# A change to a kernel

A Trainium2 kernel in raw Bass. Each change is traced through the code before it is run; then its result is given, and at the end why.

## The inputs

From the reference program:

~~~python
kernel_name = 'mk_adaln_d1_jaxref_r4_bde05e'
_drawn_inputs = setup_inputs
def setup_inputs(seed: int=0):
    np.random.seed(seed)
    _w = jnp.asarray
    def _L0_attn_setup():
        import jax, jax.numpy as jnp
        import numpy as np
        ROPE_THETA = 10000.0
        def _apply_rope(x, theta=ROPE_THETA):
            L, d_k = (x.shape[-2], x.shape[-1])
            inv_freq = 1.0 / theta ** (jnp.arange(0, d_k, 2, dtype=jnp.float32) / d_k)
            ang = jnp.arange(L, dtype=jnp.float32)[:, None] * inv_freq[None, :]
            ang = jnp.repeat(ang, 2, axis=-1)
            xr = x.reshape(x.shape[:-1] + (d_k // 2, 2))
            rot = jnp.stack((-xr[..., 1], xr[..., 0]), axis=-1).reshape(x.shape)
            return x * jnp.cos(ang) + rot * jnp.sin(ang)
        key = jax.random.key(seed)
        k1, k2, k3 = jax.random.split(key, 3)
        B, L, D = (2, 512, 512)
        std_qkv = np.sqrt(2.0 / (D + 3 * D)).astype(np.float32)
        std_o = np.sqrt(2.0 / (D + D)).astype(np.float32)
        return {'x': jax.random.normal(k1, (B, L, D), dtype=jnp.float32), 'W_qkv': jax.random.normal(k2, (3 * D, D), dtype=jnp.float32) * std_qkv, 'W_o': jax.random.normal(k3, (D, D), dtype=jnp.float32) * std_o}
    _L0_attn_in = _L0_attn_setup()
    def _L0_ffn_setup():
        import jax, jax.numpy as jnp
        import numpy as np
        TOP_K = 2
        key = jax.random.key(seed)
        k0, k1, k2, k3 = jax.random.split(key, 4)
        B, S, D, E, H = (4, 256, 512, 16, 256)
        x = jax.random.normal(k0, (B, S, D), jnp.float32) * 0.02
        Wg = jax.random.normal(k1, (E, D), jnp.float32) * 0.02
        balance_bias = jnp.zeros((E,), jnp.float32)
        W1 = jax.random.normal(k2, (E, D, H), jnp.float32) * 0.02
        W2 = jax.random.normal(k3, (E, H, D), jnp.float32) * 0.02
        return {'x': x, 'Wg': Wg, 'balance_bias': balance_bias, 'W1': W1, 'W2': W2}
    _L0_ffn_in = _L0_ffn_setup()
    _L0_c = _w((lambda *s: np.random.randn(*s).astype(np.float32) * 0.05)(4, 512))
    _L0_wmod = _w((lambda *s: np.random.randn(*s).astype(np.float32) * 0.05)(512, 6 * 512) * 512 ** (-0.5))
    _d = {'L0_attn_x': _L0_attn_in['x'], 'L0_attn_W_qkv': _L0_attn_in['W_qkv'], 'L0_attn_W_o': _L0_attn_in['W_o'], 'L0_ffn_Wg': _L0_ffn_in['Wg'], 'L0_ffn_balance_bias': _L0_ffn_in['balance_bias'], 'L0_ffn_W1': _L0_ffn_in['W1'], 'L0_ffn_W2': _L0_ffn_in['W2'], 'L0_c': _L0_c, 'L0_wmod': _L0_wmod}
    _x0 = _d['L0_attn_x']
    _d['L0_attn_x'] = jax.random.normal(jax.random.fold_in(jax.random.key(seed), 1), (4, 1024, 512), dtype=_x0.dtype)
    del _x0
    return _d
def setup_inputs(seed=0):
    import zlib
    import numpy as np
    out = dict(_drawn_inputs(seed))
    spreads = {'L0_ffn_balance_bias': (0.0, 0.8)}
    factors = {'L0_attn_W_qkv': 3.076,
     'L0_attn_W_o': 2.773,
     'L0_ffn_Wg': 4.448,
     'L0_ffn_W1': 4.239,
     'L0_ffn_W2': 4.152}
    for name, (base, spread) in spreads.items():
        noise = np.random.default_rng([zlib.crc32(name.encode()), seed]).standard_normal(out[name].shape)
        drawn = base * np.exp(spread * noise) if base else spread * noise
        out[name] = jnp.asarray(drawn.astype(out[name].dtype))
    for name, factor in factors.items():
        out[name] = (out[name] * factor).astype(out[name].dtype)
    return out
~~~

## The kernel

This version passes the check below. Parts that the changes do not touch are left out, as marked.

~~~python
import concourse.bass as bass
from concourse import mybir
from contextlib import ExitStack
B, L, D, H = 4, 1024, 512, 16
DH = D // H
E, F = 16, 256
P = 128
NT = L // P
TT = B * NT
C = D // P
HG = 4
G = H // HG
QC = 512
NQC = L // QC
EPS = 1e-5
SCALE = 1.0 / float(DH) ** 0.5
MROW = 3 * DH
# ... lines 18 to 24 stand in the diff
def norm_step(b, t):
# ... lines 26 to 32 stand in the diff
NM = len(MAXES)
HALF_MAXES = [sum(qt < 4 for h, qt, kc in MAXES), NM]
assert len(PAIRS) == STEPS and NM == 2 * STEPS
PROJECT = {project_step(i, t): (i, t) for i in range(GROUPS) for t in range(NT)}
TURN = {step + 2: it for step, it in PROJECT.items()}
NORM_A = {norm_step(b, t): (b, t) for b in range(B) for t in range(NT)}
NORM_B = {step + 1: bt for step, bt in NORM_A.items()}
NORM_C = {step + 2: bt for step, bt in NORM_A.items()}
# ... lines 41 to 50 stand in the diff
SECOND_T = {step + 3: bt for step, bt in SECOND.items()}
SECOND_L = {step + 4: bt for step, bt in SECOND.items()}
STACK_OUT = {step: (i, t // 2) for step, (i, t) in TURN.items() if t % 2}
STACK_IN = {step + 1: ij for step, ij in STACK_OUT.items()}
LOAD_X = {step - 2: bt for step, bt in NORM_A.items()}
# ... lines 56 to 73 stand in the diff
        uses.append(("project", NT * PROJECT[step][0] + PROJECT[step][1]))
    return uses
RING = [use for step in TIMELINE for use in uses_of(step)]
def place_uses():
    handed, bank, before = [-1] * BANKS, {}, {}
    for k, use in enumerate(RING):
# ... lines 80 to 85 left out
        before[use] = handed[bank[use]]
        handed[bank[use]] = k
    return bank, before
BANK, BEFORE = place_uses()
# ... lines 90 to 95 stand in the diff
    i32, u32 = mybir.dt.int32, mybir.dt.uint32
    ALU, ACT, AX = mybir.AluOpType, mybir.ActivationFunctionType, mybir.AxisListType
    ds = bass.ds
    mod_dram = nc.dram_tensor("mod_dram", [6, B, D], f32, kind="Internal").ap()
    w_dram = nc.dram_tensor("w_dram", [2, G, P, C, 384], f32, kind="Internal").ap()
    x1_dram = nc.dram_tensor("x1_dram", [TT, P, D], f32, kind="Internal").ap()
    h2_dram = nc.dram_tensor("h2_dram", [TT * P, D], f32, kind="Internal").ap()
    x_tiles = x.rearrange("b (t p) d -> (b t) p d", p=P)
    ctx = ExitStack()
    with ctx:
        def sem(name):
            return ctx.enter_context(nc.semaphore(name))
# ... lines 108 to 111 left out
        def keep(name, shape, dt=f32):
            return ctx.enter_context(nc.sbuf_tensor(name, shape, dt))
        ident_f = keep("ident_f", [P, P])
        logits = keep("logits", [P, TT, E])
        with ExitStack() as part:
            def sb(name, shape, dt=f32):
                return part.enter_context(nc.sbuf_tensor(name, shape, dt))
            w_parts = sb("w_parts", [P, 2, 2, C, 384], f32r)
            h_hi = sb("h_hi", [P, C, L], f32r)
            h_lo = sb("h_lo", [P, C, L], f32r)
            stack_t = sb("stack_t", [P, 2, 2, HG, L], f32r)
# ... lines 123 to 128 stand in the diff
            trig = sb("trig", [P, 2, 2, NT, DH])
            masks_b = sb("masks_b", [P, 2, P], bf16)
# ... lines 131 to 141 stand in the diff
            rope_b = sb("rope_b", [P, 2 * P])
            stats = sb("stats", [P, 2, 6])
            mean_var = sb("mean_var", [P, 2, 2])
            rstd = sb("rstd", [P, 2, 2])
            stats2 = sb("stats2", [P, 2, 6])
# ... lines 147 to 158 stand in the diff
            ring = part.enter_context(nc.psum_tensor("ring", [P, BANKS, 512], f32))
            y_ps = part.enter_context(nc.psum_tensor("y_ps", [P, QC], f32))
            raw_w = y_t[:, :, :].rearrange("p g l -> p (g l)")[:, 0:2 * 1536].rearrange("p (c n) -> p c n", c=2)
            w_hi_stage = w_parts[:, :, :, :, :].rearrange("p a k c n -> p (a k c n)")\
                .rearrange("p (c n) -> p c n", c=C)
            w_lo_stage = [buf[:, :, :].rearrange("p c l -> p (c l)")[:, 0:2 * 1536].rearrange("p (c n) -> p c n", c=2)
# ... lines 165 to 172 stand in the diff
            raw_mod_in = [sem("raw_mod_in0"), sem("raw_mod_in1")]
            const_ready, w_lo_out, w_hi_out = sem("const_ready"), sem("w_lo_out"), sem("w_hi_out")
            silu_step, mod_ps, mod_step, mod_ready, mod_out = (
                sem("silu_step"), sem("mod_ps"), sem("mod_step"), sem("mod_ready"), sem("mod_out"))
            with nc.Block() as block:
                @block.sync
                def _(sp):
# ... lines 180 to 188 left out
                    for k in range(6):
                        sp.wait_ge(mod_ready, k + 1)
                        sp.dma_start(mod_dram[k, :, :], mod_row[k]).then_inc(mod_out, 16)
                    sp.wait_ge(mod_out, 96)
# ... lines 193 to 198 stand in the diff
                        pool.dma_start(raw_w, w_qkv_t[:, 2 * half:2 * half + 2, :]).then_inc(raw_w_in, 16)
                        pool.wait_ge(w_split_hi, half + 1)
# ... lines 201 to 274 left out
            x_in_s = [sem("x_in0"), sem("x_in1")]
            stat_step, rstd_step, rstd_ready = sem("stat_step"), sem("rstd_step"), sem("rstd_ready")
            stat_ready, x_hat_ready, h_ready = sem("stat_ready"), sem("x_hat_ready"), sem("h_ready")
            ht_ps, ht_hi, ht_lo = sem("ht_ps"), sem("ht_hi"), sem("ht_lo")
# ... lines 279 to 291 stand in the diff
            h2t_ps, h2t_ready, logit_ps, logit_ready = (
                sem("h2t_ps"), sem("h2t_ready"), sem("logit_ps"), sem("logit_ready"))
            x1_out, h2_out = sem("x1_out"), sem("h2_out")
            PIECES = 6
            stack_dram = nc.dram_tensor("stack_dram", [GROUPS * G, P, 4, 2 * P], f32, kind="Internal").ap()
            with nc.Block() as block:
                @block.sync
                def _(sp):
# ... lines 300 to 313 left out
                    def load_mod1(b):
                        if b:
                            sp.wait_ge(h_ready, b * NT)
                        for k in (SA, CA):
                            sp.dma_start(mod_b[:, k, :], mod_dram[k, b:b + 1, :].to_broadcast([P, D]))\
                                .then_inc(mod1_in, 16)
# ... lines 320 to 333 stand in the diff
                    def stack_parts(i, j):
                        sp.wait_ge(stack_out, 16 * (G * i + j + 1))
                        if i >= 2:
                            sp.wait_ge(st_ps, STEPS * (i - 2) + (12 + 4 * j if j < 2 else STEPS))
                        if G * i + j >= 2:
                            sp.wait_ge(stack_in[j % 2], 16 * PIECES * (2 * i + j // 2))
                        cols = slice(2 * P * j, 2 * P * j + 2 * P)
                        for k, pieces in enumerate(((0, 2), (1, 2), (0, 3))):
                            for s, piece in enumerate(pieces):
# ... lines 343 to 355 stand in the diff
                        if step in LOAD_MOD2:
                            load_mod2(LOAD_MOD2[step])
# ... lines 358 to 362 left out
                            load_residual(*LOAD_RES[step])
                        if step in STACK_OUT:
# ... lines 365 to 376 stand in the diff
                            sp.dma_start(h2_dram[(b * NT + t) * P:(b * NT + t + 1) * P, :], h2[:, :]).then_inc(h2_out, 16)
                    sp.wait_ge(x1_out, 16 * TT)
                    sp.wait_ge(h2_out, 16 * TT)
                @block.tensor
                def _(pe):
                    def bank_free(use):
                        k = BEFORE[use]
                        if k < 0:
                            return
                        kind, u = RING[k]
# ... lines 387 to 393 stand in the diff
                            pe.wait_ge(parts_lo, u + 1)
# ... lines 395 to 403 stand in the diff
                            pe.wait_ge(logit_ready, u + 1)
# ... lines 405 to 452 left out
                    def turn_max(i, half):
# ... lines 454 to 459 left out
                        mm.then_inc(max_ps, 1)
                    def score_columns(step):
                        i, n = divmod(step, STEPS)
                        qc, kt, hp = PAIRS[n]
# ... lines 464 to 470 stand in the diff
                            h, bank = 2 * hp + j, BANK["columns", 2 * step + j]
                            mm = nc.tensor.matmul(ring[:, bank, q0:QC],
# ... lines 473 to 479 left out
                    def values(step):
# ... lines 481 to 487 left out
                        if first and (i or qc):
                            pe.wait_ge(y_ready, 2 * i + qc)
                        for h in range(HG):
                            mm = nc.tensor.matmul(y_ps[DH * h:DH * h + DH, q0:QC], v_tok[:, i % 2, kt, h, :],
# ... lines 492 to 500 stand in the diff
                                                  start=(g == 0), stop=(g == G - 1))
                        mm.then_inc(o_ps, 1)
# ... lines 503 to 518 left out
                    for step in TIMELINE:
# ... lines 520 to 523 left out
                        if step in NORM_C:
                            first_norm(*NORM_C[step])
                        if step in TURN:
# ... lines 527 to 532 stand in the diff
                            second_turn(*SECOND_T[step])
# ... lines 534 to 542 left out
                def _(act):
                    def exponentials(step):
                        qc, kt, hp = PAIRS[step % STEPS]
                        q0 = max(0, kt * P - qc * QC)
# ... lines 547 to 581 stand in the diff
                        if b:
                            act.wait_ge(qkv_ps, NT * (G * b - 1) + t + 1)
# ... lines 584 to 592 left out
                    def high_parts(i, t):
# ... lines 594 to 598 left out
                        cols = slice(t % 2 * P, t % 2 * P + P)
                        nc.scalar.copy(parts[:, 0:4:2, cols],
                                       ring[:, BANK[use], 0:2 * P].rearrange("p (s n) -> p s n", s=2)).then_inc(parts_hi, 1)
# ... lines 602 to 616 stand in the diff
                        if b or t:
# ... lines 618 to 620 left out
                    def take_logits(b, t):
                        use = ("logits", b * NT + t)
                        act.wait_ge(logit_ps, b * NT + t + 1)
                        nc.scalar.copy(logits[:, b * NT + t, :], ring[:, BANK[use], 0:E]).then_inc(logit_ready, 1)
                    act.wait_ge(w_lo_out, 16 * 2 * G)
# ... lines 626 to 633 stand in the diff
                            high_parts(*TURN[step])
# ... lines 635 to 638 left out
                        if step in SECOND_L:
# ... lines 640 to 651 stand in the diff
                def _(dve):
                    def maximum(i, m):
                        h, qt, kc = MAXES[m]
                        use = ("max", NM * i + m)
                        width = min((qt + 1) * P - kc * 512, 512)
# ... lines 657 to 698 stand in the diff
                            dve.wait_ge(rstd_ready, u - 1)
# ... lines 700 to 734 left out
                    def rope(i, t):
# ... lines 736 to 746 left out
                        for half in range(2):
                            lo, src = 16 * half, 16 * (1 - half)
                            nc.vector.tensor_tensor(
                                rope_b[:, :].rearrange("p (s h d) -> p s h d", s=2, d=DH)[:, :, :, lo:lo + 16],
# ... lines 751 to 798 stand in the diff
                            normalise(*NORM_B[step])
# ... lines 800 to 803 left out
                        if step in NORM_C:
                            low_norm(*NORM_C[step])
# ... lines 806 to 812 stand in the diff
                            rope(*PROJECT[step])
                @block.gpsimd
                def _(pool):
# ... lines 816 to 823 left out
                    def second_deviation(b, t):
# ... lines 825 to 827 left out
                            .then_inc(rstd2_step, 1)
# ... lines 829 to 839 stand in the diff
                        nc.gpsimd.tensor_tensor(rope_a[:, t % 2, :], rope_a[:, t % 2, :], rope_b[:, :], ALU.add)\
                            .then_inc(roped, 1)
                    for step in TIMELINE:
                        if step in NORM_A:
# ... lines 844 to 851 stand in the diff
        with ExitStack() as part:
            def sb(name, shape, dt=f32):
                return part.enter_context(nc.sbuf_tensor(name, shape, dt))
            def ps(name, shape):
                return part.enter_context(nc.psum_tensor(name, shape, f32))
# ... lines 857 to 869 left out
            with ExitStack() as inner:
                def tmp(name, shape, dt=f32):
                    return inner.enter_context(nc.sbuf_tensor(name, shape, dt))
# ... lines 873 to 903 left out
                tok_ps = inner.enter_context(nc.psum_tensor("tok_ps", [P, SLOTS], f32))
# ... lines 905 to 1025 left out
            den = sb("den", [P, 2, F])
# ... lines 1027 to 1035 left out
            with ExitStack() as inner:
                def ips(name, shape):
                    return inner.enter_context(nc.psum_tensor(name, shape, f32))
# ... lines 1039 to 1246 left out
def kernel(**inputs):
    import numpy as _np
# ... lines 1249 to 1255 stand in the diff
    out = nc.dram_tensor("out", [B, L, D], _mybir.dt.float32, kind="ExternalOutput").ap()
    adaln_block(nc, **aps, out=out)
    r = _run(nc, [arrays], core_ids=[0])
    return r.results[0]["out"]
~~~

## The check

Each version is built for the chip and then run in the instruction-level simulator with its race detector on. The run must end, and the outputs must be finite and agree with the reference within bounds. A version can fail by a data race, a semaphore race, a deadlock, NaN or inf, wrong values, a read of memory that it has not written, or a refusal by the build. The simulator fills memory that was never written with NaN and refuses most reads of bytes that still belong to an earlier tile. The race detector takes semaphore waits and drains, with what follows from them, as order. Queue order serves between TensorE's matmuls and transposes, except in the row-tile case below; on another engine it does not order a compute instruction's write after an earlier compute instruction's read, whatever the distance. It also counts as data races, when nothing orders them, two engines on one PSUM bank and 32-partition quadrant, reads included; two matmuls from different row tiles of one tiling mode into one bank and quadrant; and two Pool instructions in which different Q7 cores both read or both write the same 16 partitions, the cores being counted from each operand's start partition. A wait on an engine's compute instruction covers its earlier compute instructions. Most reads of SBUF or PSUM bytes last written under another tensor's name are refused, padding included.

## Change 1, to the kernel above

~~~diff
--- before.py
+++ after.py
@@ -18,7 +18,7 @@
 STEPS = 24
 GROUPS = B * G
 BANKS = 7
-PROBS = 3
+PROBS = 4
 PRIMED = 1
 def project_step(i, t):
     return STEPS * (i - 1) + 3 * t - 13
@@ -26,7 +26,7 @@
     return project_step(G * b, t) - 4
 def second_step(b, t):
     last = STEPS * (G * b + G - 1)
-    return last + 12 + 3 * t if t < NT // 2 else last + STEPS + 3 + 3 * (t - NT // 2)
+    return last + 12 + 3 * t if t < NT // 2 else last + STEPS + 5 + 3 * (t - NT // 2)
 PAIRS = [(qc, kt, hp) for qc in range(NQC) for kt in range(4 * (qc + 1)) for hp in range(2)]
 CHUNK_END = {n: qc for n, (qc, kt, hp) in enumerate(PAIRS) if kt == 4 * qc + 3 and hp}
 MAXES = [(h, qt, kc) for qt in range(NT) for h in range(HG) for kc in range(qt // 4 + 1)]
@@ -41,10 +41,11 @@
 MAX_FROM = {i: STEPS * (i - 1) + 1 for i in range(GROUPS)}
 SCORE = {MAX_FROM[i] + m // 2: (i, m - m % 2) for i in range(GROUPS) for m in range(NM)}
 MAX_COMBINE = {MAX_FROM[i] + HALF_MAXES[half] // 2: (i, half) for i in range(GROUPS) for half in range(2)}
-MAX_SUM = {step + 1: ih for step, ih in MAX_COMBINE.items()}
-MAX_PARTS = {step + 2: ih for step, ih in MAX_COMBINE.items()}
-MAX_TURN = {step + 3: ih for step, ih in MAX_COMBINE.items()}
+MAX_TURN = {step + 1: ih for step, ih in MAX_COMBINE.items()}
 TAKE = {STEPS * i + n + 1: (i, qc) for i in range(GROUPS) for n, qc in CHUNK_END.items()}
+DEN = {step + 1: iq for step, iq in TAKE.items()}
+DEN_EXP = {step + 1: iq for step, iq in DEN.items()}
+DEN_TIMES = {step + 2: iq for step, iq in DEN.items()}
 SECOND = {second_step(b, t): (b, t) for b in range(B) for t in range(NT)}
 SECOND_STAT = {step + 1: bt for step, bt in SECOND.items()}
 SECOND_H = {step + 2: bt for step, bt in SECOND.items()}
@@ -56,18 +57,25 @@
 LOAD_W = {project_step(i, 0) - (10 if i else 5): i for i in range(GROUPS)}
 LOAD_MOD1 = {norm_step(b, 0) - 4: b for b in range(B)}
 LOAD_MOD2 = {STEPS * (G * b + G - 1): b for b in range(B)}
+GATE_OUT = {step + 8 + n: (b, n) for step, b in LOAD_MOD2.items() for n in range(2)}
 LOAD_RES = {step - 2: bt for step, bt in SECOND.items()}
 FIRST_STEP, LAST_STEP = min(LOAD_MOD1), max(SECOND_L)
 TIMELINE = range(FIRST_STEP, LAST_STEP + 1)
+SUMS = [0 if kt == 0 else 2 if kt == 1 and qc == 0 else 1 for qc, kt, hp in PAIRS]
+def sums_upto(step):
+    i, n = divmod(step, STEPS)
+    return sum(SUMS) * i + sum(SUMS[:n + 1])
+def sums_reading(step):
+    return sums_upto(step if PAIRS[step % STEPS][1] else step + 2)
 def uses_of(step):
     uses = [("columns", 2 * step), ("columns", 2 * step + 1)] if 0 <= step < STEPS * GROUPS else []
     if step in SCORE:
         uses.append(("max", NM * SCORE[step][0] + SCORE[step][1]))
-    for kind, table in (("norm", NORM_C), ("turn", TURN), ("max_turn", MAX_TURN), ("out", SECOND),
+    for kind, table in (("norm", NORM_C), ("turn", TURN), ("max_turn", MAX_TURN), ("den", DEN), ("out", SECOND),
                         ("second_t", SECOND_T), ("logits", SECOND_L)):
         if step in table:
             major, minor = table[step]
-            uses.append((kind, (2 if kind == "max_turn" else NT) * major + minor))
+            uses.append((kind, (2 if kind in ("max_turn", "den") else NT) * major + minor))
     if step in SCORE:
         uses.append(("max", NM * SCORE[step][0] + SCORE[step][1] + 1))
     if step in PROJECT:
@@ -90,6 +98,7 @@
 SLOTS = -(-(2 * B * L + E * (P - 1)) // P)
 assert SLOTS % 4 == 0
 SA, CA, GA, SB, CB, GB = range(6)
+MB_S, MB_C = 2, 3
 def adaln_block(nc, x, w_qkv_t, w_o_t, wg_t, bal, w1, w2, c_t, w_mod, ident, masks, rope, k_ones,
                 counts, tok_ids, earlier_t, out):
     f32, f32r, bf16 = mybir.dt.float32, mybir.dt.float32r, mybir.dt.bfloat16
@@ -123,6 +132,8 @@
             parts = sb("parts", [P, 4, 2 * P], f32r)
             v_tok = sb("v_tok", [P, 2, NT, HG, DH])
             probs = sb("probs", [P, PROBS, 2, QC])
+            prob_sum = sb("prob_sum", [P, 2, 2, QC])
+            ones = sb("ones", [P, DH])
             y_t = sb("y_t", [P, G, L])
             w_out = sb("w_out", [P, G, D])
             w_gate = sb("w_gate", [P, C, E])
@@ -131,11 +142,10 @@
             ident_b = sb("ident_b", [P, P], bf16)
             k_ones_sb = sb("k_ones_sb", [P, HG])
             neg_half = sb("neg_half", [P, 1])
-            mod_b = sb("mod_b", [P, 5, D])
+            mod_b = sb("mod_b", [P, 4, D])
             x_in = sb("x_in", [P, 2, D])
-            x_res = sb("x_res", [P, D])
             x_hat = sb("x_hat", [P, D])
-            x1 = sb("x1", [P, D])
+            x1 = sb("x1", [P, 2, D])
             h2 = sb("h2", [P, D])
             h2_t = sb("h2_t", [P, C, P])
             rope_a = sb("rope_a", [P, 2, 2 * P])
@@ -147,12 +157,8 @@
             mean_var2 = sb("mean_var2", [P, 2, 2])
             rstd2 = sb("rstd2", [P, 2, 2])
             neg_max = sb("neg_max", [P, 3, NT // 2, HG])
-            row_den = sb("row_den", [P, 3, NT // 2, HG])
-            den_at = sb("den_at", [P, 2, NT // 2, HG])
             neg_all = sb("neg_all", [P, NT // 2, HG])
-            log_den = sb("log_den", [P, NT // 2, HG])
             max_tok = sb("max_tok", [P, NT // 2, MROW + 2 * HG])
-            max_row = sb("max_row", [P, QC], f32r)
             c_sb = sb("c_sb", [P, C, B])
             c_exp = sb("c_exp", [P, C, B])
             c_den = sb("c_den", [P, C, B])
@@ -165,8 +171,8 @@
                           for buf in (h_hi, h_lo)]
             raw_mod = [probs[:, 0:2, :, :].rearrange("p a b q -> p (a b) q"),
                        mod_b[:, 0:4, :]]
-            mod_row = [x_in[0:B, 0, :], x_in[0:B, 1, :], x_res[0:B, :], x_hat[0:B, :], x1[0:B, :], h2[0:B, :]]
-            mod_sign, mod_size = max_row[0:B, :].bitcast(f32), h2_t[0:B, :, :].rearrange("p c n -> p (c n)")
+            mod_row = [x_in[0:B, 0, :], x_in[0:B, 1, :], x1[0:B, 0, :], x_hat[0:B, :], x1[0:B, 1, :], h2[0:B, :]]
+            mod_sign, mod_size = prob_sum[0:B, 0, 0, :], h2_t[0:B, :, :].rearrange("p c n -> p (c n)")
             masks_f = rope_a[:, 0, :].rearrange("p (k n) -> p k n", k=2)
             const_in = sem("const_in")
             raw_w_in, w_split_hi, w_split = sem("raw_w_in"), sem("w_split_hi"), sem("w_split")
@@ -193,6 +199,7 @@
                 @block.gpsimd
                 def _(pool):
                     nc.gpsimd.memset(neg_half[:, :], -0.5).then_inc(const_ready, 1)
+                    nc.gpsimd.memset(ones[:, :], 1.0).then_inc(const_ready, 1)
                     for half in range(2):
                         if half:
                             pool.wait_ge(w_split, 1)
@@ -279,13 +286,13 @@
             qkv_ps, rope_terms, v_ready, roped = sem("qkv_ps"), sem("rope_terms"), sem("v_ready"), sem("roped")
             turn_ps, parts_hi, parts_lo = sem("turn_ps"), sem("parts_hi"), sem("parts_lo")
             stack_out, stack_in = sem("stack_out"), [sem("stack_in0"), sem("stack_in1")]
-            s_ps, s_max, s_read, max_ps, max_rows, max_in = (
-                sem("s_ps"), sem("s_max"), sem("s_read"), sem("max_ps"), sem("max_rows"), sem("max_in"))
-            neg_ready, den_exp, den_scaled, den_ready, log_ready, parts_of_max = (
-                sem("neg_ready"), sem("den_exp"), sem("den_scaled"), sem("den_ready"), sem("log_ready"), sem("parts_of_max"))
-            neg_all_ready, shift_ready = sem("neg_all_ready"), sem("shift_ready")
+            s_ps, s_max, max_ps, max_in = sem("s_ps"), sem("s_max"), sem("max_ps"), sem("max_in")
+            neg_all_ready, parts_of_max = sem("neg_all_ready"), sem("parts_of_max")
+            summed, den_ps, den_log, den_exp, y_scaled = (
+                sem("summed"), sem("den_ps"), sem("den_log"), sem("den_exp"), sem("y_scaled"))
+            gate_in, w_out_in, w_out_gated = sem("gate_in"), sem("w_out_in"), sem("w_out_gated")
             st_ps, exp_ready, pv_done, y_ready = sem("st_ps"), sem("exp_ready"), sem("pv_done"), sem("y_ready")
-            o_ps, o_gated, x1_ready, res_in = sem("o_ps"), sem("o_gated"), sem("x1_ready"), sem("res_in")
+            o_ps, x1_ready, res_in = sem("o_ps"), sem("x1_ready"), [sem("res_in0"), sem("res_in1")]
             stat2_step, stat2_ready, rstd2_step, rstd2_ready = (
                 sem("stat2_step"), sem("stat2_ready"), sem("rstd2_step"), sem("rstd2_ready"))
             x_hat2, h2_ready = sem("x_hat2"), sem("h2_ready")
@@ -320,14 +327,21 @@
                     def load_mod2(b):
                         if b:
                             sp.wait_ge(h2_ready, b * NT)
-                        for k in (GA, SB, CB):
-                            sp.dma_start(mod_b[:, k, :], mod_dram[k, b:b + 1, :].to_broadcast([P, D]))\
+                            sp.wait_ge(o_ps, b * NT)
+                            sp.wait_ge(x1_out, 16 * b * NT)
+                            sp.dma_start(w_out[:, :, :], w_o_t).then_inc(w_out_in, 16)
+                        sp.dma_start(x1[:, 1, :], mod_dram[GA, b:b + 1, :].to_broadcast([P, D])).then_inc(gate_in, 16)
+                        for k, row in ((MB_S, SB), (MB_C, CB)):
+                            sp.dma_start(mod_b[:, k, :], mod_dram[row, b:b + 1, :].to_broadcast([P, D]))\
                                 .then_inc(mod2_in, 16)
                     def load_residual(b, t):
                         u = b * NT + t
-                        if u:
-                            sp.wait_ge(x1_ready, u)
-                        sp.dma_start(x_res[:, :], x_tiles[u, :, :]).then_inc(res_in, 16)
+                        if u >= 2:
+                            sp.wait_ge(x1_out, 16 * (u - 1))
+                            sp.wait_ge(x_hat2, u - 1)
+                        if t == 1:
+                            sp.wait_ge(w_out_gated, 2 * (b + 1))
+                        sp.dma_start(x1[:, u % 2, :], x_tiles[u, :, :]).then_inc(res_in[u % 2], 16)
                     def parts_to_dram(i, j):
                         sp.wait_ge(parts_lo, NT * i + 2 * j + 2)
                         sp.dma_start(stack_dram[G * i + j, :, :, :], parts[:, :, :].bitcast(f32)).then_inc(stack_out, 16)
@@ -343,13 +357,6 @@
                                 sp.dma_start(stack_t[DH * k:DH * k + DH, i % 2, s, :, cols].bitcast(f32),
                                              stack_dram[G * i + j, :, piece, :].rearrange("(h d) n -> d h n", d=DH))\
                                     .then_inc(stack_in[j % 2], 16)
-                    def stack_max(i, half):
-                        sp.wait_ge(max_rows, 2 * i + half + 1)
-                        if i >= 2:
-                            sp.wait_ge(st_ps, STEPS * (i - 1))
-                        sp.dma_start(stack_t[MROW:MROW + 2 * HG, i % 2, 0, :, half * QC:half * QC + QC].bitcast(f32),
-                                     max_row[MROW:MROW + 2 * HG, :].bitcast(f32).unsqueeze(1).to_broadcast([2 * HG, HG, QC]))\
-                            .then_inc(max_in, 16)
                     for step in TIMELINE:
                         if step in LOAD_MOD1:
                             load_mod1(LOAD_MOD1[step])
@@ -365,12 +372,10 @@
                             parts_to_dram(*STACK_OUT[step])
                         if step in STACK_IN:
                             stack_parts(*STACK_IN[step])
-                        if step in MAX_TURN:
-                            stack_max(*MAX_TURN[step])
                         if step in SECOND_STAT:
                             b, t = SECOND_STAT[step]
                             sp.wait_ge(x1_ready, b * NT + t + 1)
-                            sp.dma_start(x1_dram[b * NT + t, :, :], x1[:, :]).then_inc(x1_out, 16)
+                            sp.dma_start(x1_dram[b * NT + t, :, :], x1[:, (b * NT + t) % 2, :]).then_inc(x1_out, 16)
                         if step in SECOND_T:
                             b, t = SECOND_T[step]
                             sp.wait_ge(h2_ready, b * NT + t + 1)
@@ -387,7 +392,7 @@
                         if kind == "columns":
                             pe.wait_ge(exp_ready, u // 2 + 1)
                         elif kind == "max":
-                            pe.wait_ge(s_read, u + 1)
+                            pe.wait_ge(s_max, u + 1)
                         elif kind == "project":
                             pe.wait_ge(rope_terms, 3 * (u + 1))
                         elif kind == "turn":
@@ -395,9 +400,11 @@
                         elif kind == "norm":
                             pe.wait_ge(ht_lo, u + 1)
                         elif kind == "max_turn":
-                            pe.wait_ge(max_rows, u + 1)
+                            pe.wait_ge(max_in, u + 1)
+                        elif kind == "den":
+                            pe.wait_ge(y_scaled, u + 1)
                         elif kind == "out":
-                            pe.wait_ge(o_gated, u + 1)
+                            pe.wait_ge(x1_ready, u + 1)
                         elif kind == "second_t":
                             pe.wait_ge(h2t_ready, u + 1)
                         else:
@@ -464,7 +471,7 @@
                         q0 = max(0, kt * P - qc * QC)
                         diagonal = kt * P >= qc * QC
                         if kt == 0 and hp == 0:
-                            pe.wait_ge(max_in, 16 * (2 * i + qc + 1))
+                            pe.wait_ge(max_in, 2 * i + qc + 1)
                         for j in range(2):
                             bank_free(("columns", 2 * step + j))
                         for j in range(2):
@@ -492,9 +499,19 @@
                                                   probs[:, (step - 1 + h // 2) % PROBS, h % 2, q0:QC],
                                                   start=first, stop=last)
                         mm.then_inc(pv_done, 1)
+                    def denominators(i, qc):
+                        use = ("den", 2 * i + qc)
+                        pe.wait_ge(summed, sums_upto(STEPS * i + (7 if qc == 0 else STEPS - 1)))
+                        bank_free(use)
+                        for h in range(HG):
+                            mm = nc.tensor.matmul(ring[DH * h:DH * h + DH, BANK[use], :], ones[:, :],
+                                                  prob_sum[:, h // 2, h % 2, :], start=True, stop=True)
+                        mm.then_inc(den_ps, 1)
                     def out_projection(b, t):
                         use = ("out", b * NT + t)
-                        pe.wait_ge(y_ready, 2 * (G * b + G - 1) + t // (NT // 2) + 1)
+                        if t == 0:
+                            pe.wait_ge(w_out_gated, 2 * (b + 1))
+                        pe.wait_ge(y_scaled, 2 * (G * b + G - 1) + t // (NT // 2) + 1)
                         bank_free(use)
                         for g in range(G):
                             mm = nc.tensor.matmul(ring[:, BANK[use], :], y_t[:, g, t * P:t * P + P], w_out[:, g, :],
@@ -527,6 +544,8 @@
                             turn(*TURN[step])
                         if step in MAX_TURN:
                             turn_max(*MAX_TURN[step])
+                        if step in DEN:
+                            denominators(*DEN[step])
                         if step in SECOND:
                             out_projection(*SECOND[step])
                         if step in SECOND_T:
@@ -547,35 +566,10 @@
                         act.wait_ge(st_ps, step + 1)
                         if step >= PROBS:
                             act.wait_ge(pv_done, (step - PROBS) // 2 + 1)
+                            act.wait_ge(summed, sums_reading(step - PROBS))
                         bank = BANK["columns", 2 * step]
                         nc.scalar.activation(probs[:, step % PROBS, :, q0:QC], ring[:, bank:bank + 2, q0:QC], ACT.Exp)\
                             .then_inc(exp_ready, 1)
-                    def row_sums(i, m):
-                        h, qt, kc = MAXES[m]
-                        use = ("max", NM * i + m)
-                        width = min((qt + 1) * P - kc * 512, 512)
-                        which, t = (0, qt) if qt < 4 else (1 + kc, qt - 4)
-                        act.wait_ge(s_max, NM * i + m + 1)
-                        if m == 0 and i:
-                            act.wait_ge(log_ready, 2 * i - 1)
-                        if m == HALF_MAXES[0] and i:
-                            act.wait_ge(den_ready, 2 * i)
-                        row = ring[:, BANK[use], 0:width]
-                        nc.scalar.activation(row, row, ACT.Exp, bias=neg_max[:, which, t, h:h + 1],
-                                             accum_out=row_den[:, which, t, h:h + 1]).then_inc(s_read, 1)
-                    def scale_chunks(i):
-                        act.wait_ge(neg_ready, i + 1)
-                        nc.scalar.activation(den_at[:, :, :, :], den_at[:, :, :, :], ACT.Exp).then_inc(den_exp, 1)
-                    def log_sums(i, half):
-                        if half:
-                            act.wait_ge(den_ready, 2 * i + 2)
-                            sums = den_at[:, 0, :, :]
-                        else:
-                            act.wait_ge(s_read, NM * i + HALF_MAXES[0])
-                            sums = row_den[:, 0, :, :]
-                        if i or half:
-                            act.wait_ge(parts_of_max, 2 * (2 * i + half))
-                        nc.scalar.activation(log_den[:, :, :], sums, ACT.Ln).then_inc(log_ready, 1)
                     def first_norm(b, t):
                         use = ("norm", b * NT + t)
                         act.wait_ge(ht_ps, b * NT + t + 1)
@@ -602,15 +596,26 @@
                     def rows_of_max(i, half):
                         use = ("max_turn", 2 * i + half)
                         act.wait_ge(max_ps, 2 * i + half + 1)
-                        if i or half:
-                            act.wait_ge(max_in, 16 * (2 * i + half))
-                        nc.scalar.copy(max_row[MROW:MROW + 2 * HG, :], ring[MROW:MROW + 2 * HG, BANK[use], :])\
-                            .then_inc(max_rows, 1)
+                        if i >= 2:
+                            act.wait_ge(st_ps, STEPS * (i - 1))
+                        row = ring[MROW:MROW + 2 * HG, BANK[use], :]
+                        nc.scalar.copy(stack_t[MROW:MROW + 2 * HG, i % 2, 0, :, half * QC:half * QC + QC],
+                                       row.unsqueeze(1).to_broadcast([2 * HG, HG, QC])).then_inc(max_in, 1)
                     def take_output(i, qc):
                         act.wait_ge(pv_done, STEPS // 2 * i + (NT // 2 if qc == 0 else STEPS // 2))
                         if i >= G:
                             act.wait_ge(o_ps, (i // G - 1) * NT + (qc + 1) * (NT // 2))
                         nc.scalar.copy(y_t[:, i % G, qc * QC:qc * QC + QC], y_ps[:, :]).then_inc(y_ready, 1)
+                    def logarithm(i, qc):
+                        use = ("den", 2 * i + qc)
+                        act.wait_ge(den_ps, 2 * i + qc + 1)
+                        den = ring[:, BANK[use], :]
+                        nc.scalar.activation(den, den, ACT.Ln).then_inc(den_log, 1)
+                    def reciprocal(i, qc):
+                        use = ("den", 2 * i + qc)
+                        act.wait_ge(den_log, 2 * i + qc + 1)
+                        den = ring[:, BANK[use], :]
+                        nc.scalar.activation(den, den, ACT.Exp, scale=-1.0).then_inc(den_exp, 1)
                     def second_turned(b, t):
                         use = ("second_t", b * NT + t)
                         act.wait_ge(h2t_ps, b * NT + t + 1)
@@ -626,8 +631,6 @@
                     for step in TIMELINE:
                         if 0 <= step < STEPS * GROUPS:
                             exponentials(step)
-                        if step in SCORE:
-                            row_sums(SCORE[step][0], SCORE[step][1])
                         if step in NORM_C:
                             first_norm(*NORM_C[step])
                         if step in TURN:
@@ -640,12 +643,10 @@
                             take_logits(*SECOND_L[step])
                         if step in TAKE:
                             take_output(*TAKE[step])
-                        if step in MAX_COMBINE and MAX_COMBINE[step][1]:
-                            scale_chunks(MAX_COMBINE[step][0])
-                        if step in MAX_SUM:
-                            log_sums(*MAX_SUM[step])
-                        if step in SCORE:
-                            row_sums(SCORE[step][0], SCORE[step][1] + 1)
+                        if step in DEN:
+                            logarithm(*DEN[step])
+                        if step in DEN_EXP:
+                            reciprocal(*DEN_EXP[step])
                         if step in PROJECT:
                             values_of(*PROJECT[step])
                 @block.vector
@@ -657,42 +658,35 @@
                         which, t = (0, qt) if qt < 4 else (1 + kc, qt - 4)
                         dve.wait_ge(s_ps, NM * i + m + 1)
                         if m == 0 and i:
-                            dve.wait_ge(s_read, NM * (i - 1) + HALF_MAXES[0])
+                            dve.wait_ge(parts_of_max, 4 * i - 2)
                         if m == HALF_MAXES[0] and i:
-                            dve.wait_ge(s_read, NM * i)
+                            dve.wait_ge(neg_all_ready, i)
                         nc.vector.tensor_reduce(neg_max[:, which, t, h:h + 1], ring[:, BANK[use], 0:width], AX.X, ALU.max,
                                                 negate=True).then_inc(s_max, 1)
-                    def chunks_of_rows(i):
-                        dve.wait_ge(s_max, NM * i + NM)
-                        if i:
-                            dve.wait_ge(parts_of_max, 4 * i)
-                            dve.wait_ge(log_ready, 2 * i)
-                        nc.vector.tensor_tensor(neg_all[:, :, :], neg_max[:, 1, :, :], neg_max[:, 2, :, :], ALU.min)\
-                            .then_inc(neg_all_ready, 1)
-                        dve.wait_ge(neg_all_ready, i + 1)
-                        nc.vector.tensor_tensor(den_at[:, :, :, :], neg_all[:, :, :].unsqueeze(1).to_broadcast([P, 2, NT // 2, HG]),
-                                                neg_max[:, 1:3, :, :], ALU.subtract).then_inc(neg_ready, 1)
-                    def sum_of_chunks(i):
-                        dve.wait_ge(den_exp, i + 1)
-                        dve.wait_ge(s_read, NM * i + NM)
-                        nc.vector.tensor_tensor(den_at[:, :, :, :], den_at[:, :, :, :], row_den[:, 1:3, :, :], ALU.mult)\
-                            .then_inc(den_scaled, 1)
-                        dve.wait_ge(den_scaled, i + 1)
-                        nc.vector.tensor_tensor(den_at[:, 0, :, :], den_at[:, 0, :, :], den_at[:, 1, :, :], ALU.add)\
-                            .then_inc(den_ready, 2)
                     def parts_of_shift(i, half):
                         u = 2 * i + half
                         neg = neg_all[:, :, :] if half else neg_max[:, 0, :, :]
-                        dve.wait_ge(log_ready, u + 1)
-                        nc.vector.tensor_tensor(log_den[:, :, :], neg, log_den[:, :, :], ALU.subtract).then_inc(shift_ready, 1)
-                        dve.wait_ge(shift_ready, u + 1)
+                        dve.wait_ge(s_max, NM * i + HALF_MAXES[half])
+                        if half:
+                            if i:
+                                dve.wait_ge(parts_of_max, 4 * i)
+                            nc.vector.tensor_tensor(neg, neg_max[:, 1, :, :], neg_max[:, 2, :, :], ALU.min)\
+                                .then_inc(neg_all_ready, 1)
+                            dve.wait_ge(neg_all_ready, i + 1)
                         if u:
                             dve.wait_ge(max_ps, u)
-                        nc.vector.tensor_copy(max_tok[:, :, MROW:MROW + 2 * HG:2].bitcast(f32r), log_den[:, :, :])\
+                        nc.vector.tensor_copy(max_tok[:, :, MROW:MROW + 2 * HG:2].bitcast(f32r), neg)\
                             .then_inc(parts_of_max, 1)
                         dve.wait_ge(parts_of_max, 2 * u + 1)
-                        nc.vector.tensor_tensor(max_tok[:, :, MROW + 1:MROW + 2 * HG:2], log_den[:, :, :],
+                        nc.vector.tensor_tensor(max_tok[:, :, MROW + 1:MROW + 2 * HG:2], neg,
                                                 max_tok[:, :, MROW:MROW + 2 * HG:2], ALU.subtract).then_inc(parts_of_max, 1)
+                    def scale_output(i, qc):
+                        use = ("den", 2 * i + qc)
+                        cols = slice(qc * QC, qc * QC + QC)
+                        dve.wait_ge(y_ready, 2 * i + qc + 1)
+                        dve.wait_ge(den_exp, 2 * i + qc + 1)
+                        nc.vector.tensor_tensor(y_t[:, i % G, cols], y_t[:, i % G, cols], ring[:, BANK[use], :], ALU.mult)\
+                            .then_inc(y_scaled, 1)
                     def statistics(b, t):
                         u = b * NT + t
                         if u >= 2:
@@ -751,48 +745,42 @@
                                 qk[:, :, :, src:src + 16],
                                 trig[:, 1, :, t, lo:lo + 16].unsqueeze(2).to_broadcast([P, 2, HG, 16]),
                                 ALU.mult).then_inc(rope_terms, 1)
-                    def gate_output(b, t):
+                    def add_residual(b, t):
                         u = b * NT + t
                         use = ("out", u)
-                        if t == 0:
-                            dve.wait_ge(mod2_in, 48 * (b + 1))
                         dve.wait_ge(o_ps, u + 1)
-                        if u:
-                            dve.wait_ge(x1_out, 16 * u)
-                            dve.wait_ge(x_hat2, u)
-                        nc.vector.tensor_tensor(x1[:, :], ring[:, BANK[use], :], mod_b[:, GA, :], ALU.mult)\
-                            .then_inc(o_gated, 1)
+                        dve.wait_ge(res_in[u % 2], 16 * (u // 2 + 1))
+                        nc.vector.tensor_tensor(x1[:, u % 2, :], ring[:, BANK[use], :], x1[:, u % 2, :], ALU.add)\
+                            .then_inc(x1_ready, 1)
                     def second_statistics(b, t):
                         u = b * NT + t
                         dve.wait_ge(x1_ready, u + 1)
                         if u >= 2:
                             dve.wait_ge(rstd2_ready, u - 1)
-                        nc.vector.bn_stats(stats2[:, u % 2, :], x1[:, :]).then_inc(stat2_step, 1)
+                        nc.vector.bn_stats(stats2[:, u % 2, :], x1[:, u % 2, :]).then_inc(stat2_step, 1)
                         wait_apart(dve, stat2_step, u + 1)
                         nc.vector.bn_aggr(mean_var2[:, u % 2, :], stats2[:, u % 2, :]).then_inc(stat2_ready, 1)
                     def second_normalise(b, t):
                         u = b * NT + t
+                        if t == 0:
+                            dve.wait_ge(mod2_in, 32 * (b + 1))
                         if u:
                             dve.wait_ge(h2_out, 16 * u)
                             dve.wait_ge(h2t_ps, u)
                         dve.wait_ge(stat2_ready, u + 1)
-                        nc.vector.scalar_tensor_tensor(out=h2[:, :], in0=x1[:, :],
-                                                       scalar=mean_var2[:, u % 2, 0:1], in1=mod_b[:, CB, :],
+                        nc.vector.scalar_tensor_tensor(out=h2[:, :], in0=x1[:, u % 2, :],
+                                                       scalar=mean_var2[:, u % 2, 0:1], in1=mod_b[:, MB_C, :],
                                                        op0=ALU.subtract, op1=ALU.mult).then_inc(x_hat2, 1)
                         dve.wait_ge(rstd2_ready, u + 1)
                         dve.wait_ge(x_hat2, u + 1)
                         nc.vector.scalar_tensor_tensor(out=h2[:, :], in0=h2[:, :],
-                                                       scalar=rstd2[:, u % 2, 1:2], in1=mod_b[:, SB, :],
+                                                       scalar=rstd2[:, u % 2, 1:2], in1=mod_b[:, MB_S, :],
                                                        op0=ALU.mult, op1=ALU.add).then_inc(h2_ready, 1)
                     for step in TIMELINE:
                         if step in SCORE:
                             maximum(SCORE[step][0], SCORE[step][1])
-                        if step in MAX_COMBINE and MAX_COMBINE[step][1]:
-                            chunks_of_rows(MAX_COMBINE[step][0])
-                        if step in MAX_SUM and MAX_SUM[step][1]:
-                            sum_of_chunks(MAX_SUM[step][0])
-                        if step in MAX_PARTS:
-                            parts_of_shift(*MAX_PARTS[step])
+                        if step in MAX_COMBINE:
+                            parts_of_shift(*MAX_COMBINE[step])
                         if step in NORM_A:
                             statistics(*NORM_A[step])
                         if step in NORM_B:
@@ -806,7 +794,9 @@
                         if step in TURN:
                             low_parts(*TURN[step])
                         if step in SECOND:
-                            gate_output(*SECOND[step])
+                            add_residual(*SECOND[step])
+                        if step in DEN_TIMES:
+                            scale_output(*DEN_TIMES[step])
                         if step in SCORE:
                             maximum(SCORE[step][0], SCORE[step][1] + 1)
                         if step in PROJECT:
@@ -829,11 +819,33 @@
                         pool.wait_ge(rstd2_step, u + 1)
                         nc.gpsimd.tensor_tensor(rstd2[:, u % 2, 1:2], rstd2[:, u % 2, 0:1], neg_half[:, :], ALU.pow)\
                             .then_inc(rstd2_ready, 1)
-                    def residual(b, t):
-                        u = b * NT + t
-                        pool.wait_ge(o_gated, u + 1)
-                        pool.wait_ge(res_in, 16 * (u + 1))
-                        nc.gpsimd.tensor_tensor(x1[:, :], x1[:, :], x_res[:, :], ALU.add).then_inc(x1_ready, 1)
+                    def sum_probs(step):
+                        i, n = divmod(step, STEPS)
+                        qc, kt, hp = PAIRS[n]
+                        q0 = max(0, kt * P - qc * QC)
+                        done = sums_upto(step) - SUMS[n]
+                        now, total = probs[:, step % PROBS, :, :], prob_sum[:, hp, :, :]
+                        if kt == 1:
+                            then = probs[:, (step - 2) % PROBS, :, :]
+                            pool.wait_ge(exp_ready, step - 1)
+                            if i or qc:
+                                pool.wait_ge(den_ps, 2 * i + qc)
+                            if q0:
+                                nc.gpsimd.tensor_copy(total[:, :, 0:q0], then[:, :, 0:q0]).then_inc(summed, 1)
+                        else:
+                            then = total
+                            pool.wait_ge(summed, sums_upto(step - 2))
+                        pool.wait_ge(exp_ready, step + 1)
+                        nc.gpsimd.tensor_tensor(total[:, :, q0:QC], then[:, :, q0:QC], now[:, :, q0:QC], ALU.add)\
+                            .then_inc(summed, 1)
+                    def gate_out_weights(b, n):
+                        if n == 0:
+                            pool.wait_ge(gate_in, 16 * (b + 1))
+                            if b:
+                                pool.wait_ge(w_out_in, 16 * b)
+                        part = w_out[:, 2 * n:2 * n + 2, :]
+                        nc.gpsimd.tensor_tensor(part, part, x1[:, 1:2, :].to_broadcast([P, 2, D]), ALU.mult)\
+                            .then_inc(w_out_gated, 1)
                     def rope_sum(i, t):
                         u = NT * i + t
                         pool.wait_ge(rope_terms, 3 * (u + 1))
@@ -844,8 +856,10 @@
                             first_deviation(*NORM_A[step])
                         if step in SECOND_STAT:
                             second_deviation(*SECOND_STAT[step])
-                        if step in SECOND:
-                            residual(*SECOND[step])
+                        if step in GATE_OUT:
+                            gate_out_weights(*GATE_OUT[step])
+                        if 0 <= step < STEPS * GROUPS and SUMS[step % STEPS]:
+                            sum_probs(step)
                         if step in PROJECT:
                             rope_sum(*PROJECT[step])
         y_dram = nc.dram_tensor("y_dram", [SLOTS * P, D], f32, kind="Internal").ap()
@@ -1249,7 +1263,8 @@
     import concourse.bacc as _bacc
     from concourse import mybir as _mybir
     from concourse.bass_utils import run_bass_kernel_spmd as _run
-    nc = _bacc.Bacc("TRN2", target_bir_lowering=False, num_devices=1)
+    nc = _bacc.Bacc("TRN2", target_bir_lowering=False, num_devices=1,
+                    dynamic_dma_scratch_size=8192)
     arrays = {**_layout(_np, {k: _np.asarray(v) for k, v in inputs.items()}), **_constants(_np)}
     aps = {name: nc.dram_tensor(name, a.shape, _mybir.dt.from_np(a.dtype), kind="ExternalInput").ap()
            for name, a in arrays.items()}
~~~

### Trace

**Step 1, the hunks in order.**
- PROBS goes 3→4. `second_step` shifts by +2 for t≥4.
- MAX_SUM and MAX_PARTS go, and MAX_TURN is one step after MAX_COMBINE. DEN, DEN_EXP, DEN_TIMES, GATE_OUT and SUMS are new.
- `uses_of` gains "den" on the PSUM ring.
- SBUF: prob_sum and ones are added. mod_b goes 5→4 rows, x_res and max_row go, x1 becomes two slots, and row_den, den_at and log_den go.
- mod_row and mod_sign move. `ones` is memset on Pool.
- Semaphores: s_read, o_gated, log_ready and others go. summed, den_ps, den_log, y_scaled, gate_in, w_out_in and w_out_gated arrive, and res_in is split in two.
- SP: `load_mod2` reloads w_out and puts the gate in x1 slot 1. `load_residual` writes x1 directly. `stack_max` goes.
- PE: `denominators`. ACT: `rows_of_max` writes stack_t, plus `logarithm` and `reciprocal`. DVE: `parts_of_shift`, `scale_output`, `add_residual`. Pool: `sum_probs`, `gate_out_weights`.
- The DMA scratch is set to 8192.

**Step 2, space.** Per partition: probs +4096, prob_sum +8192, ones +128, x1 +2048; mod_b −2048, x_res −2048, max_row −2048, row_den −192, den_at −128, log_den −64. The net is +7936 bytes. The scratch drops from the 16 KiB the Trainium skill gives for the carveout to 8192, which frees 8192. The old kernel fitted, so this fits.

**Step 3, does prob_sum hold every column before PE reads it?** For qc=0, kt=1, q0=128: `tensor_copy(total[:, :, 0:q0], ...)` fills 0:128, and the add fills 128:512 from kt=0 plus kt=1. kt=2 and kt=3 add on 256: and 384:. For qc=1, kt=1 has q0=0, so the add is full width. SUMS gives 8 for qc=0 and 14 for qc=1, 22 a group. `denominators` waits `sums_upto(24i+7)`=22i+8 and then 22i+22. All columns are written.

**Step 4, reuse of probs slots.** ACT at step s≥4 waits `pv_done (s-4)//2+1` and `summed, sums_reading(s-4)`. For a kt=0 step the reader is the sum two steps later, which `sums_reading` takes in. At s=4, step 0 (kt=0) needs sums_upto(2)=2. Pool reaches that after exp_ready 3, so no cycle arises. Overwriting total at the next kt=1 waits `den_ps, 2*i+qc`. At kt≥2, `summed` covers the read of the previous total. Closed.

**Step 5, denominators on PE and ACT.** Operands are ones [128,32] and prob_sum [128,512], both f32, with output partitions 32h and one bank. These are column tiles over full K, so no different row tiles meet. `logarithm` waits den_ps, `reciprocal` waits den_log, and `scale_output` waits den_exp and y_ready. DVE takes one PSUM input and one SBUF input, which is legal. exp(−ln d) is 1/d, and d is positive.

**Step 6, can PE block on a den bank before DVE releases it?** For i=0, qc=0: TAKE is 8, DEN 9, DEN_TIMES 11. DVE at 11 first does `maximum(...)`, which needs PE's score of step 11. Between den and that score the ring hands out at least max, two columns, max, max, two columns, max: eight uses over seven banks. If one of them receives den's bank, PE waits `y_scaled` while DVE waits `s_ps`, a cycle. The placement lines 80 to 85 are left out, so whether that happens cannot be settled here. It stays a possible hang.

**Step 7, y_t.** `take_output` for i≥4 waits o_ps for the half concerned. For i=3, qc=1: TAKE 96, DEN 97, DEN_TIMES 99. SECOND t=4 is at 72+29=101, so PE's wait on y_scaled 8 is served. For qc=0 the scaling is at 83 and SECOND t=0 at 84. Closed.

**Step 8, the gate.** For b=1, `load_mod2` waits h2_ready 8, o_ps 8 and x1_out 128. The last tile, u=7, used slot 1, and those waits cover its readers; all eight stores are issued, so 128 is a full count. Pool waits gate_in 16(b+1) and w_out_in 16b, and PE waits w_out_gated 2(b+1). The residual for t=1 (slot 1) waits w_out_gated before overwriting the gate; t=0 uses slot 0. Scaling column n of `w_out` by gate n equals gating the output. Closed.

**Step 9, maxima.** `parts_of_shift` waits s_max for its half. Reuse of neg_max waits `parts_of_max, 4*i-2` for half 0 and `neg_all_ready, i` for half 1. max_tok reuse waits max_ps. `rows_of_max` waits `st_ps, STEPS*(i-1)` before overwriting stack_t rows two groups old, and PE waits max_in per chunk. The pad rows and the removed log term are consistent with dividing later.

**Step 10, x1 slots and x1_out.** The old `gate_output` waited `x1_out, 16 * u`, so only one store was in flight. That wait is gone. What remains is `sp.wait_ge(x1_out, 16 * (u - 1))` in `load_residual`. Question: at that wait, can a store other than the first u−1 contribute?

For b=0, SECOND steps are 84, 87, 90, 93, 101, 104, 107, 110. Loads are two steps before and stores one step after. u=3: the load is at step 91, the store of u=2 also at step 91, and in SP's body LOAD_RES stands before SECOND_STAT. So the wait for 32 comes when exactly two stores are issued. Sound.

u=4: the load is at step 99, and the store of u=3 was issued at step 94. The wait is for 48 with four stores issued.

**Step 11, is store 2 complete before store 3 starts?** Store 3 waits only `x1_ready` 4. `add_residual(0,3)` waits o_ps and res_in[1]; `second_normalise` waits h2_out and h2t_ps. No printed line waits on x1_out between steps 91 and 99. Both stores may therefore be in flight on one semaphore. The Trainium skill's DMA page says completion is not FIFO per issuing engine, and that two DMAs in flight sharing a semaphore can fill each other's count. So by the count alone 48 could come from stores 0, 1 and 3 while store 2 still reads x1 slot 0, which load 4 then overwrites. The wait on `x_hat2` 3 covers DVE readers, not the store. The other tiles t=5..7 have the same-step order and are sound; the question of the count at t=4 recurs in every batch.

**Step 12, weighing.** The suspicion resting on printed lines is the x1_out wait for 48 at u=4, which by the count alone different increments could meet; the loss of x1 slot 0 would follow from it. The ring cycle of step 6 would be met earlier, but it hangs on unseen placement. A semaphore race is forecast, with a deadlock as the main alternative.

Verdict before the run: it fails with a semaphore race (chance of passing: 22 in 100).

### Result

The version deadlocked.

~~~text
DeadlockException: Deadlock detected!
simulate(): machine quiescent with 13 timeline(s) still parked — deadlock:
  Core 0: PE waits for DVE, DVE waits for PE.
  The program has branches, so an instruction said to be still to come may never run.
  Core 0: PE is stuck at I-1910 (Matmult, kernel.py:452): y_scaled (Sem150) is 0 and must be >= 1. DVE I-13092 (TensorTensor, kernel.py:688) would add 1, but comes 3 instructions after I-13087, where DVE is stuck; 31 more instructions would add to it.
  Core 0: DVE is stuck at I-13087 (TensorReduce, kernel.py:664): s_ps (Sem140) is 67 and must be >= 68. PE I-1911 (Matmult, kernel.py:457) would add 1, but comes 1 instruction after I-1910, where PE is stuck; 700 more instructions would add to it.
  Core 0: PL is stuck at I-16674 (TensorTensor, kernel.py:839): exp_ready (Sem155) is 11 and must be >= 12. ACT I-10003 (Activation, kernel.py:571) wou
~~~

## Trying a fix

Step 6 found this cycle: PE waits at `y_scaled` 0 of 1, DVE at `s_ps` 67 of 68, the second maximum of step 10. Log, reciprocal and scaling must share the den step, before later scores. Step 11's `x1_out` gap needs the stores taken in turn.

~~~diff
--- before.py
+++ after.py
@@ -45,6 +45,6 @@
 TAKE = {STEPS * i + n + 1: (i, qc) for i in range(GROUPS) for n, qc in CHUNK_END.items()}
 DEN = {step + 1: iq for step, iq in TAKE.items()}
-DEN_EXP = {step + 1: iq for step, iq in DEN.items()}
-DEN_TIMES = {step + 2: iq for step, iq in DEN.items()}
+DEN_EXP = dict(DEN)
+DEN_TIMES = dict(DEN)
 SECOND = {second_step(b, t): (b, t) for b in range(B) for t in range(NT)}
 SECOND_STAT = {step + 1: bt for step, bt in SECOND.items()}
@@ -376,4 +376,6 @@
                             b, t = SECOND_STAT[step]
                             sp.wait_ge(x1_ready, b * NT + t + 1)
+                            if b * NT + t:
+                                sp.wait_ge(x1_out, 16 * (b * NT + t))
                             sp.dma_start(x1_dram[b * NT + t, :, :], x1[:, (b * NT + t) % 2, :]).then_inc(x1_out, 16)
                         if step in SECOND_T:
~~~

In a den step ACT takes the logarithm and then the reciprocal, and DVE scales before its second maximum, so the bank is released before DVE waits for any later score. The added wait orders the increments of each store after those of the store before it, with no new semaphore or memory. The risks are left-out waits inside the den step and races or value errors that the early deadlock hid. The printed orders look closed. Chance of passing: 77 in 100.

The patched version passed the check.

The run confirms that the deadlock is gone; the patched version was not run on a chip. "must share the den step" is too strong: for the group 0 cycle, scaling in step 10 before its second `maximum` would do. "needs the stores taken in turn" is too: a semaphore per slot would also separate the counts. No run tested the store wait alone. By the count alone only the fourth store of each batch would need it: its increments are ordered neither after the load's wait for 48 nor after those of store 2, and so in each later batch. Before the last store of each batch the wait adds order that the counts do not need, giving up overlapping stores; the later slots for log, reciprocal and scaling go too.

## Why change 1 failed

The rule comes from the code and the message: an in-order engine has to issue a bank's release before any instruction that needs the use waiting for that bank. Change 1 put `scale_output`, which releases the den bank of step 9, in step 11, behind step 10's second `maximum`; the message shows PE held for that release one instruction before the matmul that would raise `s_ps` to 68. Before the change "den" was not a use of the ring, and the printed releases of scores came in the step of their use: the first `row_sums` early in it, the second late, as their scores are.

A chip would likely hang too: the Trainium skill gives DVE a strict FIFO and matmuls program order, and names unsatisfiable waits as a cause of hangs.

The trace in hindsight. Step 6 suspected the right pair, but its list of uses was short. It listed "max, two columns, max, max, two columns, max" and placed the block at step 11, omitting turn and max_turn. `PROJECT` gives (1,7) at step 8, so `TURN` is 10; `MAX_COMBINE` for (1,0) is 9, so `MAX_TURN` is 10. After den the ring hands out step 9's second max, two columns, max, turn, max_turn, and seventh, with `BANKS` = 7, step 10's second max. The bank choice is not printed, so the doubt was fair; ranking a hang that comes 89 steps earlier below the other suspicion was not.

Steps 10 and 11: the arithmetic holds, 48 being awaited at step 99 with four stores issued, and the count alone does not prove store 2 complete. The failing run stopped before that, and the patched version orders the stores, so neither run bears out the forecast of step 12.

Nor does the loss of slot 0 simply follow from the count. Store 2 and load 4 are both issued by SP, and within one ring a later packet's write comes after an earlier packet's read. By the Trainium skill's DMA page a transfer over 128 partitions is split over the engines by partition. If both are split that way, each partition's load follows the store's read in its ring. Nothing is ordered across engines, so the argument rests on that split.

To carry over. When a new use joins a shared PSUM ring and is released steps later, list every use after it in ring order, tables included, up to the one that takes its bank. Then check that the releasing engine, and each engine whose work the release waits for, issues its part before it waits, directly or through another engine, on the instruction that takes the bank next or on anything behind it on PE.
